# A change to a kernel

A Trainium2 kernel in raw Bass for eight cores. Each change is traced through the code before it is run; then its result is given, and at the end why.

## The inputs

From the reference program:

~~~python
kernel_name = 'mk_seq_postln_d1_jaxref_1024_d42590'
def setup_inputs(seed: int = 0):
    np.random.seed(seed)
    _w = jnp.asarray
    def _L0_attn_setup():
        import jax, jax.numpy as jnp
        import numpy as np
        NUM_HEADS = 16
        NEG = -1000000000.0
        def _split_heads(t, h):
            *lead, s, hd = t.shape
            return jnp.swapaxes(t.reshape(*lead, s, h, hd // h), -3, -2)
        key = jax.random.key(seed)
        ks = jax.random.split(key, 5)
        B, S, D = (4, 2048, 1024)
        scale = 1.0 / np.sqrt(D)
        return {'x': jax.random.normal(ks[0], (B, S, D), dtype=jnp.float32), 'WQ': jax.random.normal(ks[1], (D, D), dtype=jnp.float32) * scale, 'WK': jax.random.normal(ks[2], (D, D), dtype=jnp.float32) * scale, 'WV': jax.random.normal(ks[3], (D, D), dtype=jnp.float32) * scale, 'WO': jax.random.normal(ks[4], (D, D), dtype=jnp.float32) * scale}
    _L0_attn_in = _L0_attn_setup()
    def _L0_ffn_setup():
        import jax, jax.numpy as jnp
        import numpy as np
        EPS_RMS = 1e-06
        EPS_ACT = 1e-05
        def simple_rms_norm(x):
            ms = jnp.mean(jnp.square(x), axis=-1, keepdims=True)
            return x * jax.lax.rsqrt(ms + EPS_RMS)
        def activation_quant(x):
            absmax = jnp.max(jnp.abs(jax.lax.stop_gradient(x)), axis=-1, keepdims=True)
            scale = 127.0 / jnp.clip(absmax, EPS_ACT, None)
            q = jnp.clip(jnp.round(x * scale), -128.0, 127.0) / scale
            return x + jax.lax.stop_gradient(q - x)
        key = jax.random.key(seed)
        k1, k2, k3 = jax.random.split(key, 3)
        B, S, D_IN, D_OUT = (8, 8192, 1024, 1024)
        x = jax.random.normal(k1, (B, S, D_IN), dtype=jnp.float32)
        w_int8 = jax.random.randint(k2, (D_OUT, D_IN), -128, 128, dtype=jnp.int32)
        weight_scale = jnp.float32(127.0 / 0.06)
        bias = jax.random.normal(k3, (D_OUT,), dtype=jnp.float32) * 0.01
        return {'x': x, 'w_int8': w_int8, 'weight_scale': weight_scale, 'bias': bias}
    _L0_ffn_in = _L0_ffn_setup()
    _d = {
        "L0_attn_x": _L0_attn_in["x"],
        "L0_attn_WQ": _L0_attn_in["WQ"],
        "L0_attn_WK": _L0_attn_in["WK"],
        "L0_attn_WV": _L0_attn_in["WV"],
        "L0_attn_WO": _L0_attn_in["WO"],
        "L0_ffn_w_int8": _L0_ffn_in["w_int8"],
        "L0_ffn_weight_scale": _L0_ffn_in["weight_scale"],
        "L0_ffn_bias": _L0_ffn_in["bias"],
    }
    _x0 = _d["L0_attn_x"]
    _d["L0_attn_x"] = jax.random.normal(jax.random.fold_in(jax.random.key(seed), 1), (16, 2048, 1024), dtype=_x0.dtype)
    del _x0
    return _d
~~~

## The kernel

This version passes the check below. Parts that the changes do not touch are left out, as marked.

~~~python
import numpy as np
from contextlib import ExitStack
import concourse.bass as bass
import concourse.mybir as mybir
from concourse.bass_utils import run_bass_kernel_spmd
F32 = mybir.dt.float32
F16 = mybir.dt.float16
BF16 = mybir.dt.bfloat16
I32 = mybir.dt.int32
AF = mybir.ActivationFunctionType
ALU = mybir.AluOpType
AX = mybir.AxisListType
# ... lines 13 to 18 left out
NCH = 8
NT = 4 * NCH
NZ = 4
VS = 66
BASE = 16512
SIZES = (("wq", 16384), ("wk", 16384), ("wv", 16384), ("wo", 16384),
         ("w8", 16384), ("kt", 32768), ("vx", 33792), ("xt", 8192),
         ("qo", 16384), ("pt", 8192), ("os", 2048), ("z", 4096 * NZ),
         ("q16", 2048), ("qt8", 4096), ("bias", 4096), ("mask", 256),
         ("iot", 512), ("sm", 1024))
OFF = {}
_o = BASE
for _n, _s in SIZES:
    OFF[_n] = _o
# ... lines 33 to 40 stand in the diff
    for _hp in range(8):
        if _nq == 4:
            _kinds = ["d0", "d1", "d2"] + list(range(_k))
        elif _nq == 2:
            _kinds = ["e"] + list(range(0, _k, 2))
        else:
            _kinds = ["f"] + list(range(_k % 4, _k, 4))
        UNITS += [(_su, _hp, kd) for kd in _kinds]
NU = len(UNITS)
DIAGONAL = ("d0", "d1", "d2", "e", "f")
def first_block(su):
    g, q0, _ = SUBS[su]
    return 4 * (g % 4) + q0
def score_blocks(u):
    su, _, kd = UNITS[u]
    _, q0, nq = SUBS[su]
    k0 = first_block(su)
    if nq == 1:
        keys = ([k0] + list(range(k0 % 4)) if kd == "f"
                else list(range(kd, kd + 4)))
        return [(k, j * 128, q0 * 128, 128) for j, k in enumerate(keys)]
    if nq == 2:
# ... lines 63 to 73 left out
def prob_columns(u):
    kd = UNITS[u][2]
# ... lines 76 to 82 left out
def value_blocks(u):
    su, _, kd = UNITS[u]
    _, _, nq = SUBS[su]
    k0 = first_block(su)
    if kd == "e":
        return [(k0, 1, 128)], [(k0, 0, 0), (k0 + 1, 1, 256)]
    if nq == 1:
        if kd == "f":
            return ([(k, 0, 128 + k * 128) for k in range(k0 % 4)],
                    [(k0, 0, 0)])
        return [(kd + j, 0, j * 128) for j in range(4)], []
    if nq == 2:
        return [(kd + j, q, j * 256 + q * 128)
                for j in range(2) for q in range(2)], []
    if kd == "d0":
        return [(k0, q, q * 128) for q in (1, 2, 3)], [(k0, 0, 0)]
    if kd == "d1":
        return ([(k0 + 1, 2, 256), (k0 + 1, 3, 384)],
                [(k0 + 1, 1, 128), (k0 + 3, 3, 0)])
# ... lines 102 to 118 stand in the diff
    def __init__(self):
        self.pe, self.act, self.dve, self.pool, self.sp = [], [], [], [], []
        self.at = {}
        self.total = {}
        self.groups = []
        self.now = 0.0
        self.debt = 0.0
        self.open = None
        self.dve_free = 0.0
        self.hold = 0.0
# ... lines 129 to 136 stand in the diff
        self.x_there = {0, 1}
        self.flags = set()
        self.wo_left = {}
        self.s_done, self.o_done = {}, {}
        self.pv_count = {}
        self.exp_end = {}
        self.warmed = 0
        self.make()
    def tell(self, sem, name, n=1):
        self.total[sem] = self.total.get(sem, 0) + n
        self.at[name] = (sem, self.total[sem])
    def later(self, ns, fn):
        self.timed.append((self.now + ns, len(self.timed), fn))
    def spend(self, ns):
        self.now += ns
        while True:
            due = [x for x in self.timed if x[0] <= self.now]
            if not due:
                break
            x = min(due, key=lambda x: x[:2])
            self.timed.remove(x)
            x[2]()
        while (self.background and self.now >= self.hold
               and (self.dve_free <= self.now or len(self.background) > 12)):
            cost, fn = self.background.pop(0)
            self.dve_load(cost)
            fn()
    def dve_load(self, ns):
        self.dve_free = max(self.dve_free, self.now - 800.0) + ns
    def take(self, lst):
        for k, gr in enumerate(lst):
            if gr.ready():
                return lst.pop(k)
# ... lines 170 to 178 stand in the diff
        gr.left -= 1
# ... lines 180 to 186 stand in the diff
                self.open = None
        self.spend(0.0)
        return 432.0
    def step(self):
        if self.open is None:
            gr = self.take(self.main)
            if gr is None:
                return 0.0
            self.open = self.open_bank(gr)
        return self.issue(self.open)
    def fill(self, budget):
        self.debt += budget
        while self.debt > 200.0:
            ns = self.step()
            if ns == 0.0:
                self.debt = 0.0
                break
            self.debt -= ns
    def left(self):
        n = 1728.0 * len(self.main)
# ... lines 207 to 219 stand in the diff
                return
    def finish(self, gr):
        kind = gr.name[0]
        if kind in ("q", "k", "v"):
            g = gr.name[1]
            self.copies += 1
            qc = self.g % 4 if self.g >= 0 else 1
            gr.by = ("act" if qc == 0 or (qc == 1 and self.copies % 2)
                     else "dve")
            if gr.by == "act":
                self.act.append(("copy", gr))
            else:
                self.dve_load(750.0)
                self.dve.append(("copy", gr))
            self.tell("copied_" + gr.by, ("copied", gr.name))
# ... lines 235 to 237 left out
        elif kind == "wo":
            _, n, dc = gr.name
            self.wo_left[n // 4] = self.wo_left.get(n // 4, 8) - 1
            self.dve_load(750.0)
            self.dve.append(("add_wo", gr))
            self.tell("added", ("copied", gr.name))
            self.background += [
                (690.0, lambda s=s: self.dve.append((s, n, dc)))
                for s in ("z_stats", "z_max", "z_min")]
            if dc == 1:
                self.background.append((1200.0, lambda: self.z_sum(n)))
        else:
            _, n, dc = gr.name
            self.dve_load(800.0)
            self.dve.append(("add_ffn", gr))
            self.tell("added", ("copied", gr.name))
            self.background.append(
                (690.0, lambda: self.dve.append(("y_stats", n, dc))))
            if dc == 1:
                self.background.append((700.0, lambda: self.y_sum(n)))
    def projection(self, which, g, i):
        def ready():
            if g not in self.x_there:
                return False
# ... lines 262 to 268 stand in the diff
        def ready():
# ... lines 270 to 282 stand in the diff
                     and ("residual", n) in self.flags)
    def next_x(self, g, name):
        if g in (2, 5):
            self.dve.append(("ones", g, name))
            self.tell("ones", ("ones", g // 4))
        nxt = {0: 2, 1: 3, 3: 4, 4: 6, 6: 7}.get(g)
        if nxt is not None:
            self.x_chunk(nxt, ("group", name))
    def x_chunk(self, g, behind):
        sem = "x_in_v" if g in IN_V else "x_apart"
        self.pool.append(("x_chunk", g, 0, 8, sem, behind))
        self.tell(sem, ("x_chunk", g), 16)
        self.later(12000.0, lambda: self.x_there.add(g))
# ... lines 296 to 305 stand in the diff
                    if gr.name == name:
# ... lines 307 to 312 stand in the diff
            self.s_done[su] = hp
        self.act.append(("exp", u))
        self.tell("exp", ("exp", u))
        cols = sum(n for _, _, _, n in score_blocks(u))
        self.exp_end[u] = (max(self.exp_end.get(u - 1, 0.0), self.now + 600.0)
                           + 60.0 + 1.97 * cols)
        if kd in DIAGONAL:
            self.pool.append(("mask", u))
            self.tell("masked", ("masked", u))
        self.spend(316.0)
    def weighted(self, u, masked, end):
        su, hp, _ = UNITS[u]
        g, _, nq = SUBS[su]
        items = value_blocks(u)[masked]
# ... lines 327 to 332 stand in the diff
            self.force(("v", (g // 4) * 4 + k // 4, k % 4, hp // 4))
        self.pe.append(("values", u, masked, n0, total))
        self.tell("values", ("values", u, masked))
        if end:
            self.at["values", u] = self.at["values", u, masked]
        if done == total:
            self.at["summed", su, hp] = self.at["values", u, masked]
            self.hold = 0.0
            self.normalize(su, hp)
        elif total - done <= 4:
            self.hold = self.now + 2000.0
        self.spend(60.0 * len(items))
    def normalize(self, su, hp):
# ... lines 346 to 352 stand in the diff
        self.tell("normalized", ("normalized", su, hp))
        self.sp.append(("turn_o", su, hp))
        self.tell("turned%d" % (i % 2 if i >= 8 else i),
                  ("turned", su, hp), 16)
        if hp == 7:
            self.later(5500.0 if su < len(SUBS) - 1 else 3800.0,
                       lambda: self.flags.add(("turned", su)))
    def x_rows(self, n, behind):
        if n >= NT:
            return
        self.sp.append(("x_rows", n, behind))
        self.tell("x%d" % (n % NZ), ("x", n), 16)
    def z_sum(self, n):
# ... lines 366 to 375 left out
    def quantize(self, n):
        if n and ("turned_q", n - 1) not in self.at:
# ... lines 378 to 389 left out
    def quantized(self, n, ns):
# ... lines 391 to 394 left out
        def residual(j):
            self.dve.append(("residual", n, j))
            if j == 1:
                self.flags.add(("residual", n))
# ... lines 399 to 401 left out
        self.later(ns, lambda: self.background.insert(0, (400.0, integers)))
        self.later(ns + 300.0, queue_residual)
    def turn_q(self, n):
        if n >= 2 and ("group", ("ffn", n - 2, 1)) not in self.at:
# ... lines 406 to 409 left out
        self.later(4000.0, lambda: self.flags.add(("turned_q", n)))
# ... lines 411 to 438 left out
        self.later(4000.0, lambda: self.x_rows(n + NZ, ("stored", n)))
    def chunk_list(self, g):
        tiles = [4 * (g - 1) + r for r in range(4)]
        wo = [[self.wo_group(n, dc) for dc in range(2)] for n in tiles] \
            if g else [[]] * 4
        ff = [[self.ffn_group(n, dc) for dc in range(2)] for n in tiles] \
            if g else [[]] * 4
        if g + 1 < NCH:
            k = [[self.projection("k", g + 1, i)] for i in range(8)]
            q = [[self.projection("q", g + 1, i)] for i in range(8)]
            v = [[self.values(g + 1, r, dc)] for dc in range(2)
                 for r in range(4)]
        else:
# ... lines 452 to 463 stand in the diff
                     v[0], ff[2], v[1], v[2], v[3], ff[3],
                     v[4], v[5], v[6], v[7], q[0], q[1], q[2], q[3]]
            late = [q[4], q[5], q[6], q[7]]
            if g == NCH - 1:
                order = [wo[0], wo[1], ff[0], wo[2], ff[1], wo[3],
                         ff[2], ff[3]]
            if g == NCH - 2:
                order = [wo[0], wo[1], wo[2]] + order[2:7] + order[8:]
            if g == 2:
                order, late = order + late, []
        return sum(order, []), sum(late, [])
# ... lines 475 to 501 stand in the diff
        self.tell("x_apart", ("x_chunk", 1), 16)
        for i in range(8):
            self.main.append(self.projection("k", 0, i))
            self.main.append(self.projection("q", 0, i))
        for dc in range(2):
            for r in range(4):
                self.main.append(self.values(0, r, dc))
        while self.main or self.open:
            self.step()
        for n in range(NZ):
            self.x_rows(n, ("group", ("v", 0, 3, 1)))
        self.sp.append(("bias",))
        carry = []
        pairs = {}
        for p in range(NU // 2):
            pairs.setdefault(SUBS[UNITS[2 * p][0]][0], []).append(p)
        for g in range(NCH):
            self.g = g
            mine, late = self.chunk_list(g)
            if g == NCH - 1:
                mine += carry
                carry = []
# ... lines 524 to 546 stand in the diff
                if self.main and self.warmed < (12 if len(self.main) > 2
                                                else 57):
                    self.pe.append(("warm",))
                    self.warmed += 1
                    self.spend(216.0)
                else:
                    self.spend(100.0)
def build_nc():
    nc = bass.Bass("TRN2", target_bir_lowering=False)
    x_h = nc.dram_tensor("x", [BPC, S, D], F32, kind="ExternalInput")
    xt_h = nc.dram_tensor("xt", [BPC, D, S], F32, kind="ExternalInput")
    wq_h = nc.dram_tensor("wqt", [D, D], F32, kind="ExternalInput")
    wk_h = nc.dram_tensor("wkt", [D, D], F32, kind="ExternalInput")
    wv_h = nc.dram_tensor("wvt", [D, D], F32, kind="ExternalInput")
# ... lines 561 to 565 left out
    plan = Plan()
    at = plan.at
    with ExitStack() as ctx:
# ... lines 569 to 575 left out
        WO = place("WO", [128, 8192], BF16, "wo")
# ... lines 577 to 597 left out
        ps = e(nc.psum_tensor("ps", [128, 4096], F32))
        names = ["scores", "values", "group", "exp", "copied_act",
                 "quantized_act", "out_act", "consts", "mask", "copied_dve",
                 "added", "ones", "normalized", "moments", "scales",
                 "quantized_dve", "integers", "y_moments", "out_dve",
                 "iota", "masked", "power", "y_power", "x0a", "x0b",
                 "x_apart", "x_in_v", "wo", "w8", "wsc", "bias", "turned_q"]
        names += ["wk%d" % j for j in range(4)] + ["wq%d" % j for j in range(4)]
        names += ["wv%d" % j for j in range(2)]
        names += ["turned%d" % j for j in range(8)]
        names += ["x%d" % j for j in range(NZ)]
        names += ["stored%d" % j for j in range(NZ)]
        sem = {k: e(nc.semaphore("sem_" + k)) for k in names}
        block = e(nc.Block())
        def ap(t, off, *dims):
            return bass.AP(t, off, [list(d) for d in dims])
        def fresh(seen, name):
            key, value = at[name]
            if seen.get(key, 0) >= value:
                return False
            seen[key] = value
            return True
        def done(name):
            key, value = at[name]
            return sem[key], value
# ... lines 623 to 629 stand in the diff
        def sm(n, c0, c1):
            s0 = (n % 4) * 40
            return SM[:, s0 + c0:s0 + c1]
        def rows(t_h, n, c0=0, c1=D):
            g, r = n // 4, n % 4
            return ap(t_h, (g // 4) * S * D + ((g % 4) * 512 + r * 128) * D
                      + c0, (D, 128), (1, c1 - c0))
        def q_place(g, hp):
            return ((g * 8 + hp) % 16) * 512
        def prob_ap(t, u, base, c0, n):
            return ap(t, base + c0, (4096, 128), (512, 2), (1, n))
        def o_staging(su, hp):
            i = su * 8 + hp
# ... lines 643 to 647 left out
        def stationary(gr, kk):
# ... lines 649 to 658 left out
            if kind == "wo":
                c0 = q_place(n // 4, kk) + (n % 4) * 128
                return QO[:, c0:c0 + 128]
            c0 = (n % 2) * 1024 + kk * 128
            return QT8[:, c0:c0 + 128]
        def moving(gr, kk):
            kind = gr.name[0]
            if kind in ("q", "k"):
                X = XT0 if gr.name[1] in IN_V else XT1
                return X[:, kk * 512:kk * 512 + 512]
            W = {"v": WV, "wo": WO, "ffn": W8}[kind]
            c0 = kk * 1024 + gr.name[-1] * 512
            return W[:, c0:c0 + 512]
        def tensor_program(pe):
            seen = {}
# ... lines 674 to 681 stand in the diff
                        if fresh(seen, weights):
                            pe.wait_ge(*done(weights))
                        if g == 0:
                            if fresh(seen, ("x0a",)):
                                pe.wait_ge(*done(("x0a",)))
                            if fresh(seen, ("x0b",)):
                                pe.wait_ge(*done(("x0b",)))
                        elif fresh(seen, ("x_chunk", g)):
                            pe.wait_ge(*done(("x_chunk", g)))
# ... lines 691 to 699 stand in the diff
                    else:
                        if fresh(seen, ("w8",)):
                            pe.wait_ge(*done(("w8",)))
                        if fresh(seen, ("turned_q", gr.name[1])):
                            pe.wait_ge(*done(("turned_q", gr.name[1])))
                for kk in (2 * p, 2 * p + 1):
                    mm = pe.matmul(bank(gr.bank), stationary(gr, kk),
                                   moving(gr, kk), start=(kk == 0),
                                   stop=(kk == 7), skip_group_check=True)
                if p == 3:
                    mm.then_inc(sem["group"], 1)
            def scores(u):
                su, hp, _ = UNITS[u]
                g, b = SUBS[su][0], SUBS[su][0] // 4
                if fresh(seen, ("copied", ("q", g, hp))):
                    pe.wait_ge(*done(("copied", ("q", g, hp))))
                for k, _, _, _ in score_blocks(u):
# ... lines 717 to 728 stand in the diff
                                       KT[p0:p0 + 64, k0:k0 + 128],
                                       QO[p0:p0 + 64, x0:x0 + n],
                                       start=True, stop=True,
                                       skip_group_check=True)
                mm.then_inc(sem["scores"], 1)
# ... lines 734 to 745 stand in the diff
                    pe.wait_ge(*done(("masked", u)))
                items = value_blocks(u)[masked]
                for k, _, _ in items:
                    v_rows = ("copied", ("v", b * 4 + k // 4, k % 4, hp // 4))
                    if fresh(seen, v_rows):
                        pe.wait_ge(*done(v_rows))
                    if k < 12 and u == 0 and fresh(seen, ("consts",)):
# ... lines 753 to 763 stand in the diff
                            VX[:, v0:v0 + 65],
                            start=(n0 + j == 0 and not (one and s)),
                            stop=(n0 + j == total - 1
                                  and not (one and not s)),
                            skip_group_check=True)
                mm.then_inc(sem["values"], 1)
            def warm():
                if fresh(seen, ("exp", NU - 1)):
                    pe.wait_ge(*done(("exp", NU - 1)))
                pe.matmul(ps[:, 0:512], WO[:, 0:128], WO[:, 0:512],
                          start=True, stop=True, skip_group_check=True)
            for what, *of in plan.pe:
                if what == "group":
                    group(*of)
                elif what == "scores":
                    scores(*of)
                elif what == "values":
                    values(*of)
                else:
                    warm()
        def copy_target(gr):
            kind, g = gr.name[:2]
            if kind == "q":
                c0 = q_place(g, gr.name[2])
                return QO[:, c0:c0 + 512], bank(gr.bank)
            if kind == "k":
                c0 = gr.name[2] * 2048 + (g % 4) * 512
                return KT[:, c0:c0 + 512], bank(gr.bank)
# ... lines 792 to 798 stand in the diff
            def copy(gr):
                if fresh(seen, ("group", gr.name)):
                    act.wait_ge(*done(("group", gr.name)))
                act.copy(*copy_target(gr)).then_inc(sem["copied_act"], 1)
# ... lines 803 to 814 stand in the diff
                    dst = prob_ap(PT, u, p0, c0, n)
                    src = prob_ap(ps, u, s0, c0, n)
                act.activation(dst, src, AF.Exp, bias=EB, scale=0.125
                               ).then_inc(sem["exp"], 1)
            def quantize(n):
                if fresh(seen, ("scales", n)):
                    act.wait_ge(*done(("scales", n)))
                if n and fresh(seen, ("turned_q", n - 1)):
                    act.wait_ge(*done(("turned_q", n - 1)))
                act.activation(Q16[:, :], zt(n), AF.Identity,
                               bias=sm(n, 14, 15), scale=sm(n, 13, 14)
                               ).then_inc(sem["quantized_act"], 1)
            def out(n, c0, c1):
# ... lines 828 to 832 left out
            for what, *of in plan.act:
                if what == "copy":
                    copy(*of)
                elif what == "exp":
                    exp(*of)
# ... lines 838 to 841 left out
        def vector_program(dve):
# ... lines 843 to 859 left out
            def ones(g, name):
                if fresh(seen, ("group", name)):
                    dve.wait_ge(*done(("group", name)))
                dve.memset(ap(VX, 12 * 16 * VS + 64, (256 * VS, 128),
                              (VS, 4 * 16), (1, 1)), 1.0
                           ).then_inc(sem["ones"], 1)
            def normalize(su, hp):
                nq, i = SUBS[su][2], su * 8 + hp
                if fresh(seen, ("summed", su, hp)):
                    dve.wait_ge(*done(("summed", su, hp)))
                if su:
                    staged = ("turned", (i - 2) // 8, (i - 2) % 8)
                    if fresh(seen, staged):
# ... lines 873 to 886 stand in the diff
                _, n, dc = gr.name
                if fresh(seen, ("group", gr.name)):
                    dve.wait_ge(*done(("group", gr.name)))
                if fresh(seen, ("x", n)):
                    dve.wait_ge(*done(("x", n)))
                z = zt(n, dc * 512, dc * 512 + 512)
                dve.scalar_tensor_tensor(z, bank(gr.bank), 1.0, z, ALU.mult,
                                         ALU.add).then_inc(sem["added"], 1)
            def z_sum(n):
                def col(j):
                    return sm(n, j, j + 1)
                dve.drain()
                dve.bn_aggr(sm(n, 0, 2), sm(n, 16, 28))
# ... lines 900 to 902 left out
                dve.tensor_scalar(col(30), col(1), 1e-5, None, ALU.add)
                dve.tensor_scalar(col(31), col(1), 1.0 + 1e-6, 1e-11,
                                  ALU.mult, ALU.add)
# ... lines 906 to 912 left out
            def scales(n):
# ... lines 914 to 926 left out
                dve.tensor_scalar(col(14), col(13), col(12), RNE, ALU.mult,
                                  ALU.add).then_inc(sem["scales"], 1)
            def quantize(n):
# ... lines 930 to 932 left out
                dve.tensor_scalar(Q16[:, :], zt(n), sm(n, 13, 14),
                                  sm(n, 14, 15), ALU.mult, ALU.add
                                  ).then_inc(sem["quantized_dve"], 1)
            def integers(n):
                if fresh(seen, ("quantized", n)):
                    dve.wait_ge(*done(("quantized", n)))
                dve.tensor_scalar(QB[:, :], Q16[:, :], -RNE, None, ALU.add
                                  ).then_inc(sem["integers"], 1)
            def residual(n, j):
# ... lines 942 to 946 left out
                dve.scalar_tensor_tensor(z, z, sm(n, 6, 7),
                                         BIAS[:, j * 512:j * 512 + 512],
                                         ALU.mult, ALU.add)
            def add_ffn(gr):
                _, n, dc = gr.name
                if fresh(seen, ("group", gr.name)):
                    dve.wait_ge(*done(("group", gr.name)))
                if dc == 0:
                    dve.drain()
                z = zt(n, dc * 512, dc * 512 + 512)
                dve.scalar_tensor_tensor(z, bank(gr.bank), sm(n, 15, 16), z,
                                         ALU.mult, ALU.add
                                         ).then_inc(sem["added"], 1)
            def y_sum(n):
# ... lines 961 to 963 left out
                dve.tensor_scalar(sm(n, 30, 31), sm(n, 29, 30), 1e-5, None,
                                  ALU.add).then_inc(sem["y_moments"], 1)
# ... lines 966 to 972 left out
            for what, *of in plan.dve:
# ... lines 974 to 1012 left out
        def gpsimd_program(pool):
# ... lines 1014 to 1026 left out
            def x_chunk(g, k0, k1, key, behind):
                if fresh(seen, behind):
                    pool.wait_ge(*done(behind))
                x_load(g, k0, k1, key)
            def mask(u):
                if fresh(seen, ("exp", u)):
                    pool.wait_ge(*done(("exp", u)))
                if fresh(seen, ("mask",)):
                    pool.wait_ge(*done(("mask",)))
                m0, step, nb = {"d0": (0, 128, 1), "d1": (0, 128, 2),
                                "d2": (256, 128, 1), "e": (0, 256, 2),
                                "f": (0, 128, 1)}[UNITS[u][2]]
                blk = ap(PT, (u % 4) * 1024 + m0, (4096, 128), (512, 2),
                         (step, nb), (1, 128))
                msk = ap(MASK, 0, (128, 128), (0, 2), (0, nb), (1, 128))
                pool.tensor_tensor(blk, blk, msk, ALU.mult
                                   ).then_inc(sem["masked"], 1)
# ... lines 1044 to 1069 left out
            w_load(wo_h, WO, 0, 1024, "wo")
# ... lines 1071 to 1073 left out
            for what, *of in plan.pool:
# ... lines 1075 to 1082 left out
        def sync_program(sp):
            seen = {}
            def x_rows(n, behind):
                if fresh(seen, behind):
                    sp.wait_ge(*done(behind))
                sp.dma_start(zt(n), rows(x_h, n)).then_inc(
                    signal(("x", n)), 16)
            def turn_o(su, hp):
                g, q0, nq = SUBS[su]
                if fresh(seen, ("normalized", su, hp)):
                    sp.wait_ge(*done(("normalized", su, hp)))
                out, _, o0 = o_staging(su, hp)
                sp.dma_start_transpose(
                    ap(QO, q_place(g, hp) + q0 * 128, (8192, 128), (128, nq),
                       (1, 128)),
                    out[:, o0:o0 + nq * 128]).then_inc(
                        signal(("turned", su, hp)), 16)
# ... lines 1100 to 1114 left out
            for what, *of in plan.sp:
# ... lines 1116 to 1129 left out
        for name in ("x0a", "x0b", "wo", "w8", "wsc", "bias"):
            at[name,] = (name, 16)
        for j in range(4):
            at["wk", j] = ("wk%d" % j, 16)
            at["wq", j] = ("wq%d" % j, 16)
        for j in range(2):
            at["wv", j] = ("wv%d" % j, 16)
        at["iota",] = ("iota", 1)
        @block.tensor
        def _(eng):
            tensor_program(eng)
        @block.vector
        def _(eng):
            vector_program(eng)
        @block.scalar
        def _(eng):
            scalar_program(eng)
        @block.gpsimd
        def _(eng):
            gpsimd_program(eng)
        @block.sync
        def _(eng):
# ... lines 1152 to 1154 left out
def kernel(L0_attn_x, L0_attn_WQ, L0_attn_WK, L0_attn_WV, L0_attn_WO,
# ... lines 1156 to 1166 left out
    if _NC_CACHE is None:
# ... lines 1168 to 1180 left out
~~~

## The check

Each version is built for the chip and then run in the instruction-level simulator with its race detector on. The run must end, and the outputs must be finite and agree with the reference within bounds. A version can fail by a data race, a semaphore race, a deadlock, NaN or inf, wrong values, a read of memory that it has not written, or a refusal by the build. The simulator fills memory that was never written with NaN and refuses most reads of bytes that still belong to an earlier tile.

## Change 1, to the kernel above

~~~diff
--- before.py
+++ after.py
@@ -33,8 +33,14 @@
     _o += _s
 assert _o <= 229344, _o
 IN_V = (0, 2, 5)
-SUBS = [(g, 0, 4) for g in range(NCH - 1)]
-SUBS += [(NCH - 1, 0, 2), (NCH - 1, 2, 1), (NCH - 1, 3, 1)]
+SUBS = [(0, 0, 4), (1, 0, 4), (2, 0, 4), (3, 0, 2), (3, 2, 2),
+        (4, 0, 4), (5, 0, 4), (6, 0, 4), (7, 0, 2), (7, 2, 1), (7, 3, 1)]
+SUB_OF = [su for su, (_, _, _nq) in enumerate(SUBS) for _ in range(_nq)]
+END_OF_3 = 4
+WIDE = {"scores": (0, 2), "groups": (6, 7)}
+DEEP = {"scores": (0, 2, 5), "groups": (7,)}
+def deep(g):
+    return g % 4 == 3
 UNITS = []
 for _su, (_g, _q0, _nq) in enumerate(SUBS):
     _k = 4 * (_g % 4) + _q0
@@ -102,17 +108,16 @@
     if kd == "d2":
         return [(k0 + 2, 3, 384)], [(k0 + 2, 2, 256)]
     return [(kd, q, q * 128) for q in range(4)], []
-def o_place(su, hp):
+def o_place(su):
     nq = SUBS[su][2]
-    if nq == 4:
-        return 2048, 512, False
-    return 2048 + ((su * 8 + hp) % 2) * 512, nq * 65, True
+    return (512, False) if nq == 4 else (nq * 65, True)
+O_AT = 2048
 class Group:
     def __init__(self, name, ready):
         self.name = name
         self.ready = ready
         self.bank = None
-        self.follows = None
+        self.behind = None
         self.by = None
         self.left = 4
 class Plan:
@@ -129,8 +134,16 @@
         self.timed = []
         self.background = []
         self.main = []
-        self.bank_last = {0: None, 1: None}
-        self.bank_time = {0: -1.0, 1: -1.0}
+        self.freed_by = {}
+        self.bank_time = {n: -1.0 for n in range(8)}
+        self.banks = WIDE
+        self.score_bank = {}
+        self.score_behind = {}
+        self.o_behind = {}
+        self.next_place = 0
+        self.next_values = 0
+        self.rest = []
+        self.late_values = set()
         self.copies = 0
         self.g = -1
         self.proj_left = {g: 24 for g in range(NCH)}
@@ -170,9 +183,9 @@
         return None
     def open_bank(self, gr):
         held = self.open.bank if self.open is not None else None
-        gr.bank = min((k for k in (0, 1) if k != held),
+        gr.bank = min((k for k in self.banks["groups"] if k != held),
                       key=lambda k: self.bank_time[k])
-        gr.follows = self.bank_last[gr.bank]
+        gr.behind = self.freed_by.get(gr.bank)
         return gr
     def issue(self, gr):
         self.pe.append(("group", gr, 4 - gr.left))
@@ -180,7 +193,7 @@
         self.now += 432.0
         if not gr.left:
             self.tell("group", ("group", gr.name))
-            self.bank_last[gr.bank] = gr
+            self.freed_by[gr.bank] = ("copied", gr.name)
             self.finish(gr)
             self.bank_time[gr.bank] = self.now
             if gr is self.open:
@@ -207,13 +220,17 @@
         if self.open is not None:
             n += 432.0 * self.open.left
         return n
+    def close(self):
+        while self.open is not None:
+            self.issue(self.open)
     def force(self, name):
         if self.open is not None and self.open.name == name:
-            while self.open is not None:
-                self.step()
+            self.close()
         for gr in self.main:
             if gr.name == name:
                 self.main.remove(gr)
+                if len(self.banks["groups"]) == 1:
+                    self.close()
                 self.open_bank(gr)
                 while gr.left:
                     self.issue(gr)
@@ -262,7 +279,7 @@
             if which == "q" and g >= 2:
                 return self.wo_left.get(g - 2, 8) == 0
             if which == "k" and g == 4:
-                return self.s_done.get(3, -1) >= i
+                return self.s_done.get(END_OF_3, -1) >= i
             return True
         return Group((which, g, i), ready)
     def values(self, g, r, dc):
@@ -270,13 +287,12 @@
             if g not in self.x_there:
                 return False
             if g == 4:
-                return self.o_done.get(3, -1) >= dc * 4 + 3
+                return self.o_done.get(END_OF_3, -1) >= dc * 4 + 3
             return True
         return Group(("v", g, r, dc), ready)
     def wo_group(self, n, dc):
-        g, r = n // 4, n % 4
-        su = g if g < NCH - 1 else g + max(0, r - 1)
-        return Group(("wo", n, dc), lambda: ("turned", su) in self.flags
+        return Group(("wo", n, dc),
+                     lambda: ("turned", SUB_OF[n]) in self.flags
                      and ("x", n) in self.at)
     def ffn_group(self, n, dc):
         return Group(("ffn", n, dc), lambda: ("turned_q", n) in self.flags
@@ -296,10 +312,20 @@
     def scores(self, u):
         su, hp, kd = UNITS[u]
         g = SUBS[su][0]
-        if u >= 2:
-            self.now = max(self.now, self.exp_end[u - 2] + 100.0)
         self.force(("q", g, hp))
         self.force(("k", g, hp))
+        places = self.banks["scores"]
+        bank = places[self.next_place % len(places)]
+        self.next_place += 1
+        if self.open is not None and self.open.bank in (bank, bank + 1):
+            self.close()
+        behind = {self.freed_by.get(b) for b in (bank, bank + 1)} - {None}
+        self.score_bank[u] = bank
+        self.score_behind[u] = sorted(behind)
+        for name in behind:
+            if name[0] == "exp":
+                self.now = max(self.now, self.exp_end[name[1]] + 100.0)
+        self.freed_by[bank] = self.freed_by[bank + 1] = ("exp", u)
         if u and UNITS[u - 1][1] != hp:
             for name in (("q", g, hp + 1), ("k", g, hp + 1)):
                 for gr in self.main:
@@ -307,6 +333,8 @@
                         self.main.remove(gr)
                         self.main.insert(0, gr)
                         break
+        if u >= 4 and ("values", u - 4) not in self.at:
+            self.late_values.add(u)
         self.pe.append(("scores", u))
         self.tell("scores", ("scores", u))
         if u + 1 == NU or UNITS[u + 1][1] != hp:
@@ -327,6 +355,12 @@
         if not items:
             return
         n0 = self.pv_count.get((su, hp), 0)
+        if n0 == 0:
+            banks = (4, 5) if nq == 4 else (4,)
+            self.o_behind[su, hp] = sorted(
+                {self.freed_by[b] for b in banks if b in self.freed_by})
+            for b in banks:
+                self.freed_by[b] = ("normalized", su, hp)
         total = first_block(su) * nq + nq * (nq + 1) // 2
         done = self.pv_count[su, hp] = n0 + len(items)
         for k, _, _ in items:
@@ -346,7 +380,7 @@
         g, _, nq = SUBS[su]
         i = su * 8 + hp
         self.o_done[su] = hp
-        if (g, hp) == (3, 7):
+        if (su, hp) == (END_OF_3, 7):
             self.later(2000.0, lambda: self.x_chunk(5, ("summed", su, hp)))
         self.dve.append(("normalize", su, hp))
         self.dve_load(350.0 + 160.0 * nq)
@@ -452,12 +486,11 @@
             k = q = v = [[]] * 8
         late = []
         if g == 3:
-            order = [wo[0], wo[1], k[0], ff[0], wo[2], k[1],
-                     ff[1], wo[3], k[2], q[0], ff[2],
-                     q[1], k[3], q[2], ff[3], v[0], v[1], q[3],
-                     v[2], v[3]]
-            late = [v[4], v[5], v[6], v[7], k[4], q[4], k[5], q[5],
-                    k[6], q[6], k[7], q[7]]
+            order = [wo[0], wo[1], ff[0], wo[2], ff[1], wo[3], q[0],
+                     ff[2], q[1], q[2], ff[3], q[3], q[4], q[5], q[6], q[7],
+                     k[0], k[1], k[2], k[3], k[4], k[5], k[6], k[7],
+                     v[0], v[1], v[2], v[3]]
+            late = [v[4], v[5], v[6], v[7]]
         else:
             order = [wo[0], wo[1], k[0], k[1], k[2], k[3], ff[0],
                      wo[2], k[4], k[5], ff[1], k[6], wo[3], k[7],
@@ -475,27 +508,21 @@
     def behind(self, tiles):
         return ([self.wo_group(n, dc) for n in tiles for dc in range(2)]
                 + [self.ffn_group(n, dc) for n in tiles for dc in range(2)])
-    def values_pair(self, p, gap, between):
-        if p < 0:
+    def values_to(self, end, gap):
+        for u in range(self.next_values, end):
+            if self.rest and UNITS[self.rest[0]][:2] != UNITS[u][:2]:
+                self.weighted(self.rest.pop(), 1, True)
+                gap()
+            masked = value_blocks(u)[1]
+            self.weighted(u, 0, not masked)
+            if self.rest:
+                self.weighted(self.rest.pop(), 1, True)
+            if masked:
+                self.rest.append(u)
             gap()
-            between()
-            gap()
-            return
-        c, d = 2 * p, 2 * p + 1
-        masked_c, masked_d = value_blocks(c)[1], value_blocks(d)[1]
-        self.weighted(c, 0, not masked_c)
-        if UNITS[c][:2] != UNITS[d][:2]:
-            self.weighted(c, 1, True)
-            gap()
-            between()
-            self.weighted(d, 0, not masked_d)
-        else:
-            gap()
-            between()
-            self.weighted(d, 0, not masked_d)
-            self.weighted(c, 1, True)
-        self.weighted(d, 1, True)
-        gap()
+        self.next_values = max(self.next_values, end)
+        if self.rest and end == NU:
+            self.weighted(self.rest.pop(), 1, True)
     def make(self):
         self.tell("consts", ("consts",))
         self.tell("mask", ("mask",))
@@ -524,23 +551,28 @@
                 mine += self.behind([4 * g, 4 * g + 1, 4 * g + 2])
             self.main += carry + mine
             carry = late
+            self.banks = DEEP if deep(g) else WIDE
+            self.next_place = 0
             gaps = [2 * len(pairs[g])]
-            def gap():
-                ns = self.left() / max(1, gaps[0])
-                if g == NCH - 1:
-                    ns = min(ns, 600.0)
-                self.fill(ns)
+            def even():
+                self.fill(self.left() / max(1, gaps[0]))
                 gaps[0] -= 1
             for p in pairs[g]:
                 self.scores(2 * p)
-                if g % 4 == 3:
-                    self.values_pair(p - 1, gap,
-                                     lambda: self.scores(2 * p + 1))
+                self.scores(2 * p + 1)
+                if deep(g):
+                    def until():
+                        while self.now < self.exp_end[2 * p] - 150.0:
+                            if self.step() == 0.0:
+                                break
+                    self.values_to(2 * p - (p != pairs[g][0]), until)
+                    until()
                 else:
-                    self.scores(2 * p + 1)
-                    self.values_pair(p - 1, gap, lambda: None)
+                    self.values_to(2 * p, even)
+                    while gaps[0] > 2 * (pairs[g][-1] - p):
+                        even()
         self.g = NCH
-        self.values_pair(NU // 2 - 1, lambda: self.fill(1728.0), lambda: None)
+        self.values_to(NU, lambda: self.fill(1728.0))
         self.main += self.behind([NT - 1])
         while self.main or self.open or self.timed or self.background:
             if self.step() == 0.0:
@@ -623,7 +655,7 @@
         def signal(name):
             return sem[at[name][0]]
         def bank(n):
-            return ps[:, 3072 + n * 512:3584 + n * 512]
+            return ps[:, n * 512:n * 512 + 512]
         def zt(n, c0=0, c1=1024):
             z0 = (n % NZ) * 1024
             return Z[:, z0 + c0:z0 + c1]
@@ -674,8 +706,8 @@
             def group(gr, p):
                 kind = gr.name[0]
                 if p == 0:
-                    if gr.follows and fresh(seen, ("copied", gr.follows.name)):
-                        pe.wait_ge(*done(("copied", gr.follows.name)))
+                    if gr.behind and fresh(seen, gr.behind):
+                        pe.wait_ge(*done(gr.behind))
                     if kind in ("q", "k", "v"):
                         g, i = gr.name[1], gr.name[-1]
                         weights = ("w" + kind, i if kind == "v" else i // 2)
@@ -691,9 +723,7 @@
                     elif kind == "wo":
                         if fresh(seen, ("wo",)):
                             pe.wait_ge(*done(("wo",)))
-                        n = gr.name[1]
-                        g = n // 4
-                        su = g if g < NCH - 1 else g + max(0, n % 4 - 1)
+                        su = SUB_OF[gr.name[1]]
                         for hp in range(8):
                             if fresh(seen, ("turned", su, hp)):
                                 pe.wait_ge(*done(("turned", su, hp)))
@@ -717,12 +747,13 @@
                     keys = ("copied", ("k", b * 4 + k // 4, hp))
                     if fresh(seen, keys):
                         pe.wait_ge(*done(keys))
-                if u >= 2 and fresh(seen, ("exp", u - 2)):
-                    pe.wait_ge(*done(("exp", u - 2)))
+                for name in plan.score_behind[u]:
+                    if fresh(seen, name):
+                        pe.wait_ge(*done(name))
                 for k, c0, q0, n in score_blocks(u):
                     for s in range(2):
                         p0 = 64 * s
-                        o0 = (u % 2) * 1024 + s * 512 + c0
+                        o0 = (plan.score_bank[u] + s) * 512 + c0
                         k0 = hp * 2048 + k * 128
                         x0 = q_place(g, hp) + q0
                         mm = pe.matmul(ps[:, o0:o0 + n],
@@ -734,12 +765,11 @@
             def values(u, masked, n0, total):
                 su, hp, _ = UNITS[u]
                 g, _, nq = SUBS[su]
-                b, i = g // 4, su * 8 + hp
-                if n0 == 0 and i:
-                    back = 2 if nq < 4 and SUBS[(i - 2) // 8][2] < 4 else 1
-                    place_free = ("normalized", (i - back) // 8, (i - back) % 8)
-                    if fresh(seen, place_free):
-                        pe.wait_ge(*done(place_free))
+                b = g // 4
+                if n0 == 0:
+                    for name in plan.o_behind[su, hp]:
+                        if fresh(seen, name):
+                            pe.wait_ge(*done(name))
                 if fresh(seen, ("exp", u)):
                     pe.wait_ge(*done(("exp", u)))
                 if masked and fresh(seen, ("masked", u)):
@@ -753,11 +783,11 @@
                         pe.wait_ge(*done(("consts",)))
                     if k >= 12 and fresh(seen, ("ones", b)):
                         pe.wait_ge(*done(("ones", b)))
-                o_at, o_head, one = o_place(su, hp)
+                o_head, one = o_place(su)
                 for j, (k, q, c0) in enumerate(items):
                     for s in range(2):
                         p0 = (u % 4) * 1024 + s * 512 + c0
-                        o0 = o_at + s * o_head + q * 65
+                        o0 = O_AT + s * o_head + q * 65
                         v0 = (k * 16 + hp * 2 + s) * VS
                         mm = pe.matmul(
                             ps[:, o0:o0 + 65], PT[:, p0:p0 + 128],
@@ -792,7 +822,7 @@
             row, dc = (g % 4) * 4 + gr.name[2], gr.name[3]
             return (ap(VX, row * 16 * VS + dc * 8 * VS, (256 * VS, 128),
                        (VS, 8), (1, 64)),
-                    ap(ps, 3072 + gr.bank * 512, (4096, 128), (64, 8),
+                    ap(ps, gr.bank * 512, (4096, 128), (64, 8),
                        (1, 64)))
         def scalar_program(act):
             seen = {}
@@ -803,12 +833,13 @@
             def exp(u):
                 if fresh(seen, ("scores", u)):
                     act.wait_ge(*done(("scores", u)))
-                if u >= 4 and fresh(seen, ("values", u - 4)):
-                    act.wait_ge(*done(("values", u - 4)))
                 if u == 0 and fresh(seen, ("consts",)):
                     act.wait_ge(*done(("consts",)))
+                if u >= 4 and u in plan.late_values \
+                        and fresh(seen, ("values", u - 4)):
+                    act.wait_ge(*done(("values", u - 4)))
                 c0, n = prob_columns(u)
-                p0, s0 = (u % 4) * 1024, (u % 2) * 1024
+                p0, s0 = (u % 4) * 1024, plan.score_bank[u] * 512
                 if n == 512:
                     dst, src = PT[:, p0:p0 + 1024], ps[:, s0:s0 + 1024]
                 else:
@@ -873,14 +904,14 @@
                         dve.wait_ge(*done(staged))
                 out, o_row, o0 = o_staging(su, hp)
                 r0 = 168 + (i % 2) * 8
-                o_at, o_head, _ = o_place(su, hp)
+                o_head, _ = o_place(su)
                 dve.reciprocal(
                     ap(SM, r0, (256, 128), (4, 2), (1, nq)),
-                    ap(ps, o_at + 64, (4096, 128), (o_head, 2), (65, nq)))
+                    ap(ps, O_AT + 64, (4096, 128), (o_head, 2), (65, nq)))
                 dve.drain()
                 dve.tensor_tensor(
                     ap(out, o0, (o_row, 128), (64, 2), (128, nq), (1, 64)),
-                    ap(ps, o_at, (4096, 128), (o_head, 2), (65, nq), (1, 64)),
+                    ap(ps, O_AT, (4096, 128), (o_head, 2), (65, nq), (1, 64)),
                     ap(SM, r0, (256, 128), (4, 2), (1, nq), (0, 64)),
                     ALU.mult).then_inc(sem["normalized"], 1)
             def add_wo(gr):
~~~

### Trace

**Step 1. Hunks in order.**
- `SUBS` now splits chunk 3 in two; `SUB_OF`, `END_OF_3`, `WIDE`, `DEEP`, `deep` are new.
- `o_place` loses its offset: value sums always start at `O_AT = 2048` (PSUM bank 4).
- `Group.follows` becomes `behind`; `bank_last` becomes `freed_by`, indexed by PSUM bank 0..7.
- `open_bank`, `issue`, `close`, `force`: group banks are (6, 7) or (7,).
- Ready conditions for k(4), v(4), wo use `END_OF_3` and `SUB_OF`.
- `scores` picks a bank pair from (0, 2) or (0, 2, 5) and records `score_behind`; `late_values` is new.
- `weighted` records `o_behind`; x chunk 5 follows `(END_OF_3, 7)`.
- Chunk 3 gets a new order; `values_to` with `rest` replaces `values_pair`.
- The emitters follow the plan: `bank(n)`, score offsets, waits before values, exp waits, `normalize` addresses.

**Step 2. Unit arithmetic.** Units per chunk: 24, 56, 88, then (3,0,2) with k=12 gives 7*8=56 and (3,2,2) with k=14 gives 8*8=64, then 24, 56, 88, then 56+32+32. The total is 576 and every chunk is even, so no pair straddles chunks. `SUB_OF` has 32 entries: 12,13 -> 3; 14,15 -> 4; 28,29 -> 8; 30 -> 9; 31 -> 10. For k0=12, `total = 12*2+3 = 27`, and the units give 3 + 6*4 = 27, so start and stop flags land on the right matmuls.

**Step 3. Is the sum in bank 4 safe with one place instead of two?** Two heads of 130 columns fit in 512. At n0 = 0, `o_behind` takes `freed_by[4]`, which is `("normalized", previous)`. PE waits for it, so no write meets the DVE read. The clearing start is on the first head only, as `not (one and s)` says.

**Step 4. Transition wide -> deep (chunk 2 to 3).** The last two units of chunk 2 are still owed, with sums in banks 4 and 5. The first deep pair takes banks 0 and 2; then `values_to(2p)`, since `p != pairs[g][0]` is false, finishes chunk 2. The next score takes banks 5, 6. `freed_by[5]` is `("normalized", 2, 7)`, and `freed_by[6]` a `("copied", ...)`. An open group in bank 6 is closed first by `self.open.bank in (bank, bank + 1)`, so `freed_by[6]` is current. Both waits are emitted from `plan.score_behind[u]`. `sorted` compares differing first strings, so mixed tuples cause no error.

**Step 5. Transition deep -> wide (3 to 4).** Three units of chunk 3 are owed; the first pair's `values_to(2p)` finishes them in bank 4. Sub 5's first sum takes banks 4 and 5: `{normalized(4,7), exp(last in 5)}`. A group in bank 6 gets `behind = ("exp", u)`. Could that exp wait on values queued after the group? With U the first unit of chunk 4, exp(U-1) is late on values(U-5), which the last deep `values_to(U-3)` already put on PE. No cycle.

**Step 6. The removed unconditional wait of exp on values(u-4).** PT has four slots. If `("values", u-4)` was in `at` when scores(u) was planned, all its matmuls precede scores(u) on PE. The Trainium skill's TensorE page states that MATMULs start and complete in program order, and exp waits for scores(u). So the slot is free. Otherwise u is in `late_values` and the wait stays. Mask writes on Pool are ordered through `("masked", u-4)` before the masked values.

**Step 7. Can a late wait deadlock?** Deep: at scores(2p+1) `next_values` is 2p-3, so exp(2p+1) waits for values(2p-3), which is first in the following `values_to`. It needs exp(2p-3), already earlier on ACT, and if it opens a head, normalized of the previous head, queued on DVE in the previous round. A DVE `integers` ahead of that has its ACT quantize ahead of exp(2p+1). No loop.

**Step 8. The masked half.** If 2p-4 is an "e", exp(2p) waits for its masked half, behind scores(2p+1). Would scores(2p+1) force a q group? Heads have 7 or 8 units, so 2p+1 is in the same head. In the final chunk the heads of subs 9 and 10 have four units, the first an "f": 2p-4 = f makes the next head start at 2p, whose force precedes exp(2p). Copies in chunks 3 go to DVE (`qc` = 3), so ACT is not blocked.

**Step 9. Wide with 3-unit heads (chunk 4).** `rest` may hold 2p-3; exp(2p+1) is then late. On a head change the rest is issued first; otherwise `weighted(2p-2, 0)` comes before it and could force a v group. A v copy sent to ACT would sit behind exp(2p+1), a cycle. The first such place is the third pair, needing v(4,2,0). That group is in chunk 3's `order`, ready after head 3 of sub 4, and sits ahead of `carry` and `mine` in `main`. Two pairs of `even` gaps run before it, each about 1.5 groups or more. It should be out by then, though this rests on plan timing.

**Step 10. One group bank.** In `force`, `len(self.banks["groups"]) == 1` closes the open group, so `min` never gets an empty sequence. `close` ends because `issue` clears `open` at left 0.

**Step 11. Overwrites.** K(4,i) waits for `s_done[4] >= i`; v(4) for `o_done[4]`; x chunk 5 for summed(4,7), after every read of chunk 3's V rows. `turn_o` for sub 3 writes columns 0..255 of a q place while sub 4 reads 256..511.

**Step 12. Staging.** `o_staging` is left out; `normalize` waits for turned i-2 with i = su*8+hp, and the turned semaphores use i % 2, consistent with the renumbering.

**Step 13. Tail.** `warm` writes bank 0 after exp(NU-1), the last exp; later groups use bank 7. `rest` is empty at NU, since the last unit is unmasked.

**Step 14. Weighing.** No fault is established. The riskiest new access is exp's write to PT without its own wait, closed by `self.late_values.add(u)` together with in-order PE completion. The residual doubts are the timing-dependent force in step 9 and the unprinted staging. A pass is forecast.

Verdict before the run: it passes the check (chance of passing: 73 in 100).

### Result

The version passed the check. It also gave the right result on a Trainium2 chip.

## Why change 1 passed

A near version deadlocked:

~~~text
DeadlockException: Deadlock detected!
simulate(): machine quiescent with 5 timeline(s) still parked — deadlock:
  Core 0: DVE waits for PE, PE waits for DVE.
  Core 0: DVE is stuck at I-10951 (EventSemaphore, just before kernel.py:908): sem_values (Sem101) is 239 and must be >= 240. PE I-3172 (Matmult, kernel.py:792) would add 1, but comes 17 instructions after I-3155, where PE is stuck; 520 more instructions would add to it.
[cut]
~~~

From that version to this one:

~~~diff
--- before.py
+++ after.py
@@ -566,5 +566,5 @@
                             if self.step() == 0.0:
                                 break
-                    self.values_to(2 * p - 1, until)
+                    self.values_to(2 * p - (p != pairs[g][0]), until)
                     until()
                 else:
~~~

The weak point is the entry from chunk 2 into chunk 3. Two units of chunk 2 still owe their value matmuls. The first deep pair takes banks 0 and 2, and the next score unit takes banks 5 and 6 under `DEEP`. Chunk 2's last head holds bank 5, since `banks = (4, 5) if nq == 4` set `freed_by[5]` to `("normalized", 2, 7)`. PE therefore waits for that normalize before this score unit.

`self.values_to(2 * p - (p != pairs[g][0]), until)` subtracts nothing at the first pair, so both units go onto PE ahead of the wait. The near version's `2 * p - 1` leaves chunk 2's last unit behind it. Normalize then needs that unit, and PE needs normalize.

The message agrees. Chunks 0 to 2 have 24 + 56 + 88 = 168 units, and the 72 diagonal ones signal twice, which makes 240 increments. DVE stands at 239 of 240, so exactly the last unit is missing. The message names Sem101 as `sem_values`; that I-3155 is the wait before the bank 5 score is likely.

Later deep pairs may hold one unit back, because their sums use bank 4 only. The rule comes from the code's waits and PE's program order; the message confirms the cycle. Chunk 7's entry has the same shape, but the near version stopped before it.

The trace in hindsight. The forecast was right. Step 4 decided it: it worked out that the first deep `values_to(2p)` "finishes chunk 2" before the score unit that takes banks 5 and 6 and waits for `("normalized", 2, 7)`. It did not say that one unit less would close a cycle, and step 14 named the exp write to PT as the riskiest access instead. The recounts hold: 576 units, a total of 27 for k0 = 12, two units owed on entry and three on exit. Step 9 rested on plan timing, and step 12 on staging that is left out. For this build the pass settles both: no cycle through a forced value group, and no fault in staging.

To carry over. When a software pipeline changes its PSUM bank set between phases, check at the first iteration of the new phase that every matmul needed to free a reused bank is issued on PE before the matmul that waits for that bank.
